# Start-up path of a fused cross-attention and expert-FFN kernel: constant-load semaphores split, bulk weight loads and scratch clears moved to another DMA queue, activation tables loaded early

A Trainium2 kernel in raw Bass, reviewed for correctness before it was run.

## The reference

~~~python
import numpy as np
import jax
import jax.numpy as jnp
def _softmax(x, axis=-1):
    return jax.nn.softmax(x, axis=axis)
def _gelu(x):
    return jax.nn.gelu(x, approximate=True)
def _silu(x):
    return jax.nn.silu(x)
def _sigmoid(x):
    return jax.nn.sigmoid(x)
def _layernorm(x, axis=-1, eps=1e-05):
    m = jnp.mean(x, axis=axis, keepdims=True)
    v = jnp.var(x, axis=axis, keepdims=True)
    return (x - m) / jnp.sqrt(v + eps)
def _scatter_add(tgt, idx, src, axis=0):
    return tgt.at[idx].add(src)
def _segment_sum(src, seg, n):
    return jax.ops.segment_sum(src, seg, n)
kernel_name = 'mk_xattn_ffn_d1_seqx_r8_6a6c9f'
def setup_inputs(seed: int=0):
    np.random.seed(seed)
    _w = jnp.asarray
    def _rec_inputs():
        import jax
        import jax.numpy as jnp
        _rk = jax.random.key(seed)
        x = -0.0003929 + 0.9999 * jax.random.normal(jax.random.fold_in(_rk, 1), (16, 256, 128), jnp.float32)
        _lenS = 256 - jax.random.randint(jax.random.fold_in(_rk, 7), (16,), 0, max(1, 256 // 4) + 1, jnp.int32)
        _lenS2 = 1601 - jax.random.randint(jax.random.fold_in(_rk, 8), (16,), 0, max(1, 1601 // 4) + 1, jnp.int32)
        _ctx_1024P = jax.random.normal(jax.random.fold_in(_rk, 11), (16, 16, 128), jnp.float32)
        _ctx_1024c = jax.random.dirichlet(jax.random.fold_in(_rk, 511), 0.3 * jnp.ones((16,), jnp.float32), (16, 1601))
        _ctx_1024t = jnp.einsum('bsk,bkd->bsd', _ctx_1024c, _ctx_1024P)
        _ctx_1024t = _ctx_1024t * jax.lax.rsqrt(jnp.mean(jnp.square(_ctx_1024t)) + 1e-12) * 0.953939
        ctx_1024 = 2.81802e-05 + 1.00001 * (_ctx_1024t + 0.3 * jax.random.normal(jax.random.fold_in(_rk, 611), (16, 1601, 128), jnp.float32))
        _validS = jnp.arange(256)[None, :] < _lenS[:, None]
        _validS2 = jnp.arange(1601)[None, :] < _lenS2[:, None]
        _causal = jnp.tril(jnp.ones((256, 256), dtype=bool))
        mask_BxS2_ik0 = jnp.where(jnp.broadcast_to(_validS2[:, :], (16, 1601)), 0, 1).astype(jnp.int32)
        return (x, ctx_1024, mask_BxS2_ik0)
    x, ctx_1024, mask_BxS2_ik0 = _rec_inputs()
    def _L0_xattn_setup():
        import jax, jax.numpy as jnp
        import numpy as np
        D = 128
        NEG = -1000000000.0
        key = jax.random.key(seed)
        ks = jax.random.split(key, 9)
        B, Lq, Lk, d = (8, 256, 256, D)
        s = 1.0 / np.sqrt(d)
        return {'hm_tokens': jax.random.normal(ks[0], (B, Lq, d), jnp.float32), 'text_tokens': jax.random.normal(ks[1], (B, Lk, d), jnp.float32), 'text_mask': jax.random.randint(ks[2], (B, Lk), 0, 2, jnp.int32), 'Wq': jax.random.normal(ks[3], (d, d), jnp.float32) * s, 'bq': jnp.zeros((d,), jnp.float32), 'Wk': jax.random.normal(ks[4], (d, d), jnp.float32) * s, 'bk': jnp.zeros((d,), jnp.float32), 'Wv': jax.random.normal(ks[5], (d, d), jnp.float32) * s, 'bv': jnp.zeros((d,), jnp.float32)}
    _L0_xattn_all = _L0_xattn_setup()
    _L0_xattn_in = {k: v for k, v in _L0_xattn_all.items() if k in ('Wq', 'bq', 'Wk', 'bk', 'Wv', 'bv')}
    del _L0_xattn_all
    def _L0_ffn_setup():
        import jax, jax.numpy as jnp
        import numpy as np
        DIM = 128
        HIDDEN = 256
        N_EXPERTS = 8
        TOP_K = 2
        EPS = 1e-06
        def rms_norm(x, scale, eps=EPS):
            ms = jnp.mean(jnp.square(x.astype(jnp.float32)), axis=-1, keepdims=True)
            s = scale.astype(jnp.float32) * jax.lax.rsqrt(ms + eps)
            return x * s.astype(x.dtype)
        def moe_linear(xf, ids, W):
            E = W.shape[0]
            out = jnp.zeros((xf.shape[0], W.shape[1]), dtype=xf.dtype)
            for e in range(E):
                out = out + jnp.where((ids == e)[:, None], xf @ W[e].T, 0.0)
            return out
        key = jax.random.key(seed)
        k1, k2, k3, k4 = jax.random.split(key, 4)
        x = jax.random.normal(k1, (4, 512, DIM), dtype=jnp.float32)
        norm_scale = jnp.ones((DIM,), dtype=jnp.float32)
        w_router = jax.random.normal(k2, (N_EXPERTS, DIM), dtype=jnp.float32) / np.sqrt(DIM)
        lim_up = np.sqrt(6.0 / (DIM + 2 * HIDDEN))
        w_up = jax.random.uniform(k3, (N_EXPERTS, 2 * HIDDEN, DIM), dtype=jnp.float32, minval=-lim_up, maxval=lim_up)
        lim_dn = np.sqrt(6.0 / (HIDDEN + DIM))
        w_down = jax.random.uniform(k4, (N_EXPERTS, DIM, HIDDEN), dtype=jnp.float32, minval=-lim_dn, maxval=lim_dn)
        return {'x': x, 'norm_scale': norm_scale, 'w_router': w_router, 'w_up': w_up, 'w_down': w_down}
    _L0_ffn_all = _L0_ffn_setup()
    _L0_ffn_in = {k: v for k, v in _L0_ffn_all.items() if k in ('norm_scale', 'w_router', 'w_up', 'w_down')}
    del _L0_ffn_all
    return {'x': x, 'ctx_1024': ctx_1024, 'mask_BxS2_ik0': mask_BxS2_ik0, 'L0_xattn_Wq': _L0_xattn_in['Wq'], 'L0_xattn_bq': _L0_xattn_in['bq'], 'L0_xattn_Wk': _L0_xattn_in['Wk'], 'L0_xattn_bk': _L0_xattn_in['bk'], 'L0_xattn_Wv': _L0_xattn_in['Wv'], 'L0_xattn_bv': _L0_xattn_in['bv'], 'L0_ffn_norm_scale': _L0_ffn_in['norm_scale'], 'L0_ffn_w_router': _L0_ffn_in['w_router'], 'L0_ffn_w_up': _L0_ffn_in['w_up'], 'L0_ffn_w_down': _L0_ffn_in['w_down']}
def reference(x, ctx_1024, mask_BxS2_ik0, L0_xattn_Wq, L0_xattn_bq, L0_xattn_Wk, L0_xattn_bk, L0_xattn_Wv, L0_xattn_bv, L0_ffn_norm_scale, L0_ffn_w_router, L0_ffn_w_up, L0_ffn_w_down):
    import jax
    import jax.numpy as jnp
    def _L0_xattn_ref(hm_tokens, text_tokens, text_mask, Wq, bq, Wk, bk, Wv, bv):
        import jax, jax.numpy as jnp
        import numpy as np
        D = 128
        NEG = -1000000000.0
        d = hm_tokens.shape[-1]
        Q = hm_tokens @ Wq + bq
        K = text_tokens @ Wk + bk
        V = text_tokens @ Wv + bv
        scores = jnp.einsum('bqd,bkd->bqk', Q, K) / jnp.sqrt(jnp.float32(d))
        scores = jnp.where(text_mask[:, None, :] == 0, jnp.float32(NEG), scores)
        attn = jax.nn.softmax(scores, axis=-1)
        return jnp.einsum('bqk,bkd->bqd', attn, V)
    def _L0_ffn_ref(x, norm_scale, w_router, w_up, w_down):
        import jax, jax.numpy as jnp
        import numpy as np
        DIM = 128
        HIDDEN = 256
        N_EXPERTS = 8
        TOP_K = 2
        EPS = 1e-06
        def rms_norm(x, scale, eps=EPS):
            ms = jnp.mean(jnp.square(x.astype(jnp.float32)), axis=-1, keepdims=True)
            s = scale.astype(jnp.float32) * jax.lax.rsqrt(ms + eps)
            return x * s.astype(x.dtype)
        def moe_linear(xf, ids, W):
            E = W.shape[0]
            out = jnp.zeros((xf.shape[0], W.shape[1]), dtype=xf.dtype)
            for e in range(E):
                out = out + jnp.where((ids == e)[:, None], xf @ W[e].T, 0.0)
            return out
        B, S, D = x.shape
        skip = x
        xn = rms_norm(x, norm_scale)
        scores = (xn @ w_router.T).astype(jnp.float32)
        scores_topk, idx = jax.lax.top_k(scores, TOP_K)
        weights = jax.nn.softmax(scores_topk, axis=-1)
        xf = jnp.broadcast_to(xn[..., None, :], (B, S, TOP_K, D)).reshape(-1, D)
        ids = idx.reshape(-1)
        up = moe_linear(xf, ids, w_up)
        u, gate = jnp.split(up, 2, axis=-1)
        h = u * jax.nn.silu(gate)
        down = moe_linear(h, ids, w_down)
        down = down.reshape(B, S, TOP_K, D)
        out = jnp.sum(down * weights[..., None].astype(down.dtype), axis=-2)
        return out + skip
    x = x + _L0_xattn_ref(_layernorm(x, axis=-1), ctx_1024, mask_BxS2_ik0, L0_xattn_Wq, L0_xattn_bq, L0_xattn_Wk, L0_xattn_bk, L0_xattn_Wv, L0_xattn_bv)
    x = x + _L0_ffn_ref(_layernorm(x, axis=-1), L0_ffn_norm_scale, L0_ffn_w_router, L0_ffn_w_up, L0_ffn_w_down)
    return x
_drawn_inputs = setup_inputs
def setup_inputs(seed=0):
    import zlib
    import numpy as np
    out = dict(_drawn_inputs(seed))
    spreads = {'L0_xattn_bq': (0.0, 0.357),
     'L0_xattn_bk': (0.0, 0.8),
     'L0_xattn_bv': (0.0, 0.1),
     'L0_ffn_norm_scale': (1.0, 0.2)}
    factors = {}
    for name, (base, spread) in spreads.items():
        noise = np.random.default_rng([zlib.crc32(name.encode()), seed]).standard_normal(out[name].shape)
        drawn = base * np.exp(spread * noise) if base else spread * noise
        out[name] = jnp.asarray(drawn.astype(out[name].dtype))
    for name, factor in factors.items():
        out[name] = (out[name] * factor).astype(out[name].dtype)
    return out
~~~

## The kernel before

This version passed the check below.

Parts that the change does not touch are left out, as marked.

~~~python
from contextlib import ExitStack
import concourse.bass as bass
from concourse import mybir
F32 = mybir.dt.float32
I32 = mybir.dt.int32
U32 = mybir.dt.uint32
ALU = mybir.AluOpType
ACT = mybir.ActivationFunctionType
AX = mybir.AxisListType
P = 128
LN_EPS = 1e-5
RMS_EPS = 1e-6
MASKED = -1e30
LOWEST = -3.4e38
BANK = 512
def wait(eng, sem, value):
    if not isinstance(value, int) or value > 0:
        eng.wait_ge(sem, value)
def xattn_moe(nc, x, ctx_rows, ctx_cols, mask, wq, wk_t, wv, bq, bk, bv, norm_scale, w_router_t,
              w_up_t, w_down_t, out):
    B, SQ, D = x.shape
    SK = ctx_rows.shape[1]
    E, _, H2 = w_up_t.shape
    H = H2 // 2
    QT = SQ // P
    UNITS = B * QT
    TOK = B * SQ
    KT = -(-SK // P)
    TAIL = SK - (KT - 1) * P
    GROUPS = -(-KT // 4)
    HC = H // P
    SCALE = float(D) ** -0.5
    assert D == P and QT == 2 and B % 2 == 0 and B >= 6 and GROUPS == 4 and TAIL < P and HC == 2 and E == 8
    PAIRS = B // 2
    RING = 4
    TOP_K = 2
    GROUPS_D = 2
    GU = [UNITS * 5 // 8, UNITS * 3 // 8]
    GB = [TOP_K * n + E for n in GU]
    NB = sum(GB)
    FIRST_UNIT = [0, GU[0]]
    FIRST_BLOCK = [0, GB[0]]
    GOT = 2
    CH = 4
    SB = 2 * CH
    CHUNKS = [n // CH for n in GB]
    READY = GU[0] + 3
    SPLIT = READY // 4
    SCATTERS = [3, 2]
    assert NB % SB == 0 and GB[0] % CH == 0 and CHUNKS[0] % 2 == 0 and 1 < SPLIT < PAIRS
    def batch_part(t):
        return P if t < KT - 1 else TAIL
    x_tiles = x.rearrange("b (t p) d -> b p t d", p=P)
    out_tiles = out.rearrange("b (t p) d -> p (b t) d", p=P)
    rows_in = [nc.dram_tensor(f"rows_in{g}", [GB[g] * P, D], F32, kind="Internal").ap() for g in range(GROUPS_D)]
    rows_out = [nc.dram_tensor(f"rows_out{g}", [GB[g] * P, D], F32, kind="Internal").ap() for g in range(GROUPS_D)]
    mbias_dram = nc.dram_tensor("mbias_dram", [B, SK], F32, kind="Internal").ap()
    st = ExitStack()
    with st:
        def sb(name, shape, dt=F32):
            return st.enter_context(nc.sbuf_tensor(name, shape, dt))
        def sem(name):
            return st.enter_context(nc.semaphore(name))
# ... lines 64 to 66 left out
        wr_sb = sb("wr_sb", [P, E])
        wup_sb = sb("wup_sb", [P, E, H2])
        wdn_sb = sb("wdn_sb", [P, E, HC, D])
        bq_col = sb("bq_col", [P, 1])
        bk_col = sb("bk_col", [P, 1])
# ... lines 72 to 74 left out
        spare = sb("spare", [P, 8])
        minus_half = sb("minus_half", [P, 2])
        iota_i = sb("iota_i", [P, E], I32)
        iota_f = sb("iota_f", [P, E])
        x_in = sb("x_in", [P, 2, QT, D])
        xn1 = sb("xn1", [P, 2, QT, D])
        ctx_sb = sb("ctx_sb", [P, 2, KT, D])
        ctxt_sb = sb("ctxt_sb", [P, 2, SK])
        mask_i = sb("mask_i", [B, SK], I32)
        mbias_rows = sb("mbias_rows", [B, SK])
        mbias = sb("mbias", [P, 2, SK])
        xt_sb = sb("xt_sb", [P, SQ])
        qt_sb = sb("qt_sb", [P, SQ])
        gt_sb = sb("gt_sb", [P, 2, SQ])
        qbk = sb("qbk", [P, 2, QT])
        st1 = sb("st1", [P, QT, 6])
        mv1 = sb("mv1", [P, QT, 2])
        ve1 = sb("ve1", [P, QT])
        rstd1 = sb("rstd1", [P, QT])
        attention = sb("attention", [P, max(2 * (2 * SK + KT * P), UNITS * TOP_K * D)])
        scores = attention[:, 0:2 * SK].rearrange("p (a n) -> p a n", a=2)
        probs = attention[:, 2 * SK:4 * SK].rearrange("p (a n) -> p a n", a=2)
        probs_t = attention[:, 4 * SK:4 * SK + 2 * KT * P].rearrange("p (a n) -> p a n", a=2)
        smax = sb("smax", [P, RING])
        smax2 = sb("smax2", [P, RING])
        ebias = sb("ebias", [P, RING])
        esum = sb("esum", [P, RING])
        rsum = sb("rsum", [P, RING])
        o_t = sb("o_t", [P, 2, P])
        x1 = sb("x1", [P, RING, D])
        st2 = sb("st2", [P, 6])
        mv2 = sb("mv2", [P, 2])
        ve2 = sb("ve2", [P, 2])
        rstd2 = sb("rstd2", [P, 2])
        y = sb("y", [P, 2, D])
        xc = sb("xc", [P, D])
        xn2 = sb("xn2", [P, 2, D])
        xnt = sb("xnt", [P, 2, P])
        logits = sb("logits", [P, E])
        top = sb("top", [P, 8])
        top_i = sb("top_i", [P, 8], U32)
        top_f = sb("top_f", [P, 2, 2])
        sdiff = sb("sdiff", [P, 1])
        e2 = sb("e2", [P, 2, 1])
        den = sb("den", [P, 1])
        hot = sb("hot", [P, TOP_K, UNITS, E])
        gate_all = sb("gate_all", [P, UNITS, TOP_K])
        xn2_all = sb("xn2_all", [P, UNITS, D])
        base_all = sb("base_all", [P, UNITS, D])
        place = sb("place", [P, TOP_K, UNITS], I32)
        ones = sb("ones", [P, P])
        before = sb("before", [P, P])
        zeros = sb("zeros", [P, D])
        keep = [sb(f"keep{g}", [P, E, GU[g]]) for g in range(GROUPS_D)]
        count_i = sb("count_i", [P, GB[0]], I32)
        count_f = sb("count_f", [P, GB[0]])
        rows128 = sb("rows128", [P, GU[0]])
        rank = sb("rank", [P, GU[0] * E])
        total = sb("total", [P, E * GU[0]])
        upto = sb("upto", [P, E * GU[0]])
        filled = sb("filled", [P, E * GU[0]])
        blocks = sb("blocks", [P, E])
        blocks_end = sb("blocks_end", [P, E])
        first = sb("first", [P, E * GU[0]])
        spot = sb("spot", [P, GU[0] * E])
        spot_k = sb("spot_k", [P, TOP_K, GU[0] * E])
        place_f = sb("place_f", [P, TOP_K, GU[0]])
        past = sb("past", [P, GB[0], E])
        owner_f = sb("owner_f", [P, GB[0]])
        owner = sb("owner", [P, NB], I32)
        blk_x = sb("blk_x", [P, 2, CH, D])
        blk_xt = sb("blk_xt", [P, 2, P])
        th = sb("th", [P, 2, H])
        sg = sb("sg", [P, 2, H])
        hid = sb("hid", [P, 2, H])
        hid_t = sb("hid_t", [P, 2, HC * P])
        blk_y = sb("blk_y", [P, 2, CH, D])
        got = attention[:, 0:UNITS * TOP_K * D].rearrange("p (u c d) -> p u c d", u=UNITS, c=TOP_K)
        ps = st.enter_context(nc.psum_tensor("ps", [P, 8, BANK], F32))
        ps_scores = ps[:, 0:4, :].rearrange("p a b -> p (a b)")
        ps_turn = ps[:, 4:6, :]
        ps_o = ps[:, 6, :]
        ps_misc = ps[:, 7, :]
        s_consts = sem("consts_loaded")
        s_experts = sem("experts_loaded")
        s_mbias = [sem(f"mbias_loaded{j}") for j in range(2)]
        s_x = [sem(f"x_loaded{j}") for j in range(2)]
        s_ctx = [sem(f"ctx_loaded{j}") for j in range(2)]
        s_ctxt = [sem(f"ctxt_loaded{j}") for j in range(2)]
        s_mask = sem("mask_loaded")
        s_mrows = sem("mask_bias_made")
        s_mstore = sem("mask_bias_stored")
        s_stored = sem("stored")
        s_cleared = sem("rows_cleared")
        s_blk = [sem(f"block_rows_loaded{j}") for j in range(2)]
        s_ybuf = [sem(f"result_buffer_stored{j}") for j in range(2)]
        s_scat = [sem(f"rows_scattered{g}") for g in range(GROUPS_D)]
        s_got = [sem(f"rows_gathered{n}") for n in range(UNITS // GOT)]
        s_pool = sem("pool_consts_set")
        s_ident = sem("ident_ready")
        s_xb = sem("x_plus_bv_ready")
        s_base = sem("base_ready")
        s_keep = sem("xn2_kept")
        s_zeros = sem("zeros_set")
        s_tables = sem("dispatch_tables_set")
        s_scores = sem("scores_ready")
        s_turned = sem("probs_turned")
        s_pv = sem("pv_done")
        s_attn = sem("attn_ready")
        s_xt = sem("xt_ready")
        s_qt = sem("qt_ready")
        s_gt = sem("gt_ready")
        s_rt = sem("rt_ready")
        s_logits = sem("logits_ready")
        s_rank = sem("rank_ready")
        s_bxt = sem("block_turned")
        s_up = sem("up_ready")
# ... lines 192 to 240 left out
        PLAN_STEPS = 13
# ... lines 242 to 262 left out
                step(0, k)
                if k < 2:
                    slot(PAIRS, k + 1)
                for part in second_group.get(k, ()):
                    part(1)
            with eng.Fori(1, NB // SB - 1) as i:
                for k in range(SB):
                    step(i, k)
            for k in range(SB):
                step(NB // SB - 1, k)
            for k in range(2):
                step(NB // SB, k)
        def shift(i, k, d, n):
            return (i, k + d) if 0 <= k + d < n else (i + (1 if d > 0 else -1), k + d - (n if d > 0 else -n))
        @block.sync
        def _(sp):
            def load(i, j, first=False):
                b = 2 * i + j
                wait(sp, s_xn1, b - 1)
                wait(sp, s_xb, b - 1)
                sp.dma_start(x_in[:, j], x_tiles[b]).then_inc(s_x[j], 16)
                wait(sp, s_scores, QT * (b - 1))
                sp.dma_start(ctxt_sb[:, j], ctx_cols[b]).then_inc(s_ctxt[j], 16)
                if isinstance(i, int) and b == 0:
                    sp.wait_ge(s_mstore, 16)
                wait(sp, s_max, QT * (b - 1))
                sp.dma_start(mbias[:, j], mbias_dram[b].partition_broadcast(P)).then_inc(s_mbias[j], 16)
                wait(sp, s_pv, QT * (b - 1))
                sp.dma_start(ctx_sb[:, j, 0:KT - 1],
                             ctx_rows[b][0:(KT - 1) * P].rearrange("(t p) d -> p t d", p=P)).then_inc(s_ctx[j], 16)
                sp.dma_start(ctx_sb[0:TAIL, j, KT - 1], ctx_rows[b][(KT - 1) * P:SK]).then_inc(s_ctx[j], 16)
            sp.dma_start(mask_i[:], mask).then_inc(s_mask, 16)
            for dst, src in ((wq_sb[:], wq), (wkt_sb[:], wk_t), (bq_col[:], bq), (bk_col[:], bk)):
                sp.dma_start(dst, src).then_inc(s_consts, 16)
            load(0, 0)
            for dst, src in ((wv_sb[:], wv), (wr_sb[:], w_router_t), (bv_rows[:], bv.partition_broadcast(P)),
                             (norm_rows[:], norm_scale.partition_broadcast(P))):
                sp.dma_start(dst, src).then_inc(s_consts, 16)
            load(0, 1)
            sp.dma_start(wup_sb[:], w_up_t.rearrange("e d h -> d e h")).then_inc(s_experts, 16)
            sp.dma_start(wdn_sb[:], w_down_t.rearrange("e (c p) d -> p e c d", p=P)).then_inc(s_experts, 16)
            sp.wait_ge(s_zeros, 1)
            for g in range(GROUPS_D):
                sp.dma_start(rows_in[g].rearrange("(n p) d -> p n d", p=P),
                             zeros[:].unsqueeze(1).broadcast_to([P, GB[g], D])).then_inc(s_cleared, 16)
            with sp.Fori(1, PAIRS) as i:
                load(i, 0)
                load(i, 1)
            in_chunks = [t.rearrange("(c t p) d -> c p t d", t=CH, p=P) for t in rows_in]
            out_chunks = [t.rearrange("(c t p) d -> c p t d", t=CH, p=P) for t in rows_out]
            def load_chunk(c, i, j):
                g = 0 if c < CHUNKS[0] else 1
                wait(sp, s_bxt, CH * (2 * i + j - 1))
                sp.dma_start(blk_x[:, j], in_chunks[g][2 * i + j - g * CHUNKS[0]]).then_inc(s_blk[j], 16)
            def store_chunk(c, i, j):
                g = 0 if c < CHUNKS[0] else 1
                sp.wait_ge(s_y2, CH * (2 * i + j + 1))
                sp.dma_start(out_chunks[g][2 * i + j - g * CHUNKS[0]], blk_y[:, j]).then_inc(s_ybuf[j], 16)
            def chunk_pairs(i, n):
                with sp.Fori(i, n) as i2:
                    for j in range(2):
                        load_chunk(2 * i + 2, i2 + 1, j)
                        store_chunk(2 * i, i2, j)
            sp.wait_ge(s_scat[0], 16 * TOP_K * GU[0])
            for j in range(2):
                load_chunk(j, 0, j)
            LAST, END = CHUNKS[0] // 2, sum(CHUNKS) // 2
            chunk_pairs(0, LAST - 1)
            sp.wait_ge(s_scat[1], 16 * TOP_K * GU[1])
            for j in range(2):
                load_chunk(2 * LAST + j, LAST, j)
                store_chunk(2 * LAST - 2 + j, LAST - 1, j)
            chunk_pairs(LAST, END - 1)
            for j in range(2):
                store_chunk(2 * END - 2 + j, END - 1, j)
            for u in range(0, UNITS, 4):
                sp.wait_ge(s_final, u + 4)
                sp.dma_start(out_tiles[:, u:u + 4], base_all[:, u:u + 4]).then_inc(s_stored, 16)
            sp.wait_ge(s_stored, 16 * UNITS // 4)
        N_CONSTS = 8 * 16
        @block.gpsimd
        def _(pool):
            def make_xb(i, j):
                b = 2 * i + j
                pool.wait_ge(s_x[j], 16 * (i + 1))
                wait(pool, s_base, QT * (b - 1))
                wait(pool, s_xn2, QT * (b - 1))
                for t in range(QT):
                    last = pool.tensor_tensor(x1[:, 2 * j + t], x_in[:, j, t], bv_rows[:], ALU.add)
                last.then_inc(s_xb, 1)
            def rstd_of_x(i, j):
                pool.wait_ge(s_ve1, 2 * i + j + 1)
                wait(pool, s_xn1, 2 * i + j)
                pool.tensor_tensor(rstd1[:], ve1[:], minus_half[:], ALU.pow).then_inc(s_rs1, 1)
            def slot_first(i, k):
                u = 4 * i + k
                if is_unit(u - 2):
                    pool.wait_ge(s_y, u - 1)
                    pool.tensor_tensor(base_all[:, bass.ds(u - 2, 1)],
                                       x1[:, (k - 2) % 4:(k - 2) % 4 + 1], y[:, (k - 2) % 2:(k - 2) % 2 + 1],
                                       ALU.add).then_inc(s_base, 1)
                if k % 2 == 1 and is_unit(u + 3):
                    rstd_of_x(i + 1, k // 2)
                if k == 3 and is_unit(u + 1):
                    make_xb(i + 1, 0)
                if k == 1 and is_unit(u):
                    make_xb(i, 1)
            def slot_second(i, k):
                u = 4 * i + k
                if is_unit(u - 1):
                    pool.wait_ge(s_ve2, u)
                    wait(pool, s_xn2, u - 1)
                    pool.tensor_tensor(rstd2[:], ve2[:], minus_half[:], ALU.pow).then_inc(s_rs2, 1)
            def scatter(g, n):
                u, c = FIRST_UNIT[g] + n // TOP_K, n % TOP_K
                if n == 0:
                    pool.wait_ge(s_cleared, 16 * GROUPS_D)
                    pool.wait_ge(s_place, g + 1)
                    pool.wait_ge(s_keep, FIRST_UNIT[g] + GU[g])
                pool.indirect_dma_start(rows_in[g], bass.IndirectOffsetOnAxis(ap=place[:, c, u:u + 1], axis=0),
                                        xn2_all[:, u], None).then_inc(s_scat[g], 16)
            pool.memset(zeros[:], 0.0).then_inc(s_zeros, 1)
            pool.memset(ident[:], 0.0).then_inc(s_pool, 1)
            pool.memset(minus_half[:], -0.5).then_inc(s_pool, 1)
            pool.iota(iota_i[:], pattern=[[1, E]], base=0, channel_multiplier=0).then_inc(s_pool, 1)
            pool.wait_ge(s_pool, 3)
            pool.affine_select(out=ident[:], in_=ident[:], compare_op=ALU.not_equal, fill=1.0, base=0,
                               pattern=[[-1, P]], channel_multiplier=1).then_inc(s_ident, 1)
# ... lines 391 to 393 left out
            pool.memset(ones[:], 1.0).then_inc(s_tables, 1)
            for g in range(GROUPS_D):
                pool.memset(keep[g][:], 1.0).then_inc(s_tables, 1)
            pool.iota(count_i[:], pattern=[[1, GB[0]]], base=0, channel_multiplier=0).then_inc(s_tables, 1)
            pool.wait_ge(s_tables, 4)
            for g in range(GROUPS_D):
                pool.memset(keep[g][:, :, 0:1], 0.0).then_inc(s_tables, 1)
            pool.affine_select(out=before[:], in_=ones[:], compare_op=ALU.is_gt, fill=0.0, base=0,
# ... lines 402 to 404 left out
            pool.tensor_scalar(rows128[:], count_f[:, 0:GU[0]], float(P), None, ALU.mult).then_inc(s_tables, 1)
            pool.wait_ge(s_consts, N_CONSTS)
            make_xb(0, 0)
            for k in range(4):
# ... lines 409 to 412 left out
                    slot_first(i, k)
                    slot_second(i, k)
            def scatters(sent, n):
                end = min(sent + n, TOP_K * GU[0])
                for n in range(sent, end):
                    scatter(0, n)
                return end
            sent = 0
            for i in range(SPLIT, PAIRS + 1):
                for k in range(4):
                    slot_first(i, k)
                    if READY < 4 * i + k:
                        sent = scatters(sent, SCATTERS[0])
                    slot_second(i, k)
                    if READY <= 4 * i + k < UNITS:
                        sent = scatters(sent, SCATTERS[1])
            assert sent == TOP_K * GU[0]
            for n in range(TOP_K * GU[1]):
                scatter(1, n)
            for u in range(UNITS):
                g = 0 if u < GU[0] else 1
                if u == FIRST_UNIT[g]:
                    for j in range(2):
                        pool.wait_ge(s_ybuf[j], 16 * sum(CHUNKS[:g + 1]) // 2)
                if u == 0:
                    pool.wait_ge(s_exp, UNITS)
                    pool.wait_ge(s_turned, GROUPS * UNITS)
                    pool.wait_ge(s_pv, UNITS)
                for c in range(TOP_K):
                    pool.indirect_dma_start(got[:, u, c], None, rows_out[g],
                                            bass.IndirectOffsetOnAxis(ap=place[:, c, u:u + 1], axis=0)).then_inc(s_got[u // GOT], 16)
        @block.scalar
        def _(act):
            act.wait_ge(s_mrows, 1)
            act.dma_start(mbias_dram, mbias_rows[:]).then_inc(s_mstore, 16)
            act.wait_ge(s_consts, N_CONSTS)
            def prep_xt(i, j):
                b = 2 * i + j
                act.wait_ge(s_xt, b + 1)
                wait(act, s_qt, b)
                act.activation(xt_sb[:], ps_misc[:, 0:SQ], ACT.Copy).then_inc(s_xtc, 1)
            def prep_qt(i, j):
                b = 2 * i + j
                act.wait_ge(s_qt, b + 1)
                wait(act, s_gt, b)
                act.activation(qt_sb[:], ps_misc[:, 0:SQ], ACT.Identity, bias=bq_col[:]).then_inc(s_qtc, 1)
            def exp_unit(i, k):
                u = 4 * i + k
                act.wait_ge(s_ebias, u + 1)
                wait(act, s_turned, GROUPS * (u - 1))
                wait(act, s_rsum, u - 3)
                act.activation(probs[:, k % 2], scores[:, k % 2], ACT.Exp, bias=ebias[:, k:k + 1], scale=SCALE,
                               accum_out=esum[:, k:k + 1]).then_inc(s_exp, 1)
            def slot(i, k):
                u = 4 * i + k
                nxt = (i, k // 2 + 1) if k < 2 else (i + 1, 0)
                prep = k % 2 == 0 and is_unit(u + 2)
                if prep:
                    prep_xt(*nxt)
                if is_unit(u):
                    wait(act, s_pv, u - 1)
                    for g in range(GROUPS - 1):
                        if g == 2 and prep:
                            prep_qt(*nxt)
                        act.wait_ge(s_turned, GROUPS * u + g + 1)
                        act.activation(probs_t[:, k % 2, g * BANK:(g + 1) * BANK], ps_turn[:, g % 2],
                                       ACT.Copy).then_inc(s_pt_act, 1)
                if is_unit(u + 1):
                    exp_unit(*((i, k + 1) if k < 3 else (i + 1, 0)))
                if is_unit(u):
                    act.wait_ge(s_pv, u + 1)
                    wait(act, s_attn, u - 1)
                    act.activation(o_t[:, k % 2], ps_o[:, 0:P], ACT.Copy).then_inc(s_ot, 1)
                if is_unit(u - 2):
                    act.wait_ge(s_sd, u - 1)
                    wait(act, s_gates, u - 3)
                    act.activation(e2[:, (k - 2) % 2], sdiff[:], ACT.Exp).then_inc(s_e2, 1)
                if is_unit(u - 1):
                    act.wait_ge(s_rt, u)
                    wait(act, s_logits, u - 2)
                    act.activation(xnt[:, (k - 1) % 2], ps_misc[:, 0:P], ACT.Copy).then_inc(s_rtc, 1)
                    act.activation(xn2_all[:, bass.ds(u - 1, 1)], xn2[:, (k - 1) % 2:(k - 1) % 2 + 1],
                                   ACT.Copy).then_inc(s_keep, 1)
            prep_xt(0, 0)
            prep_qt(0, 0)
            exp_unit(0, 0)
            def block_xt(i, k):
                m = SB * i + k
                act.wait_ge(s_bxt, m + 1)
                wait(act, s_up, m - 1)
                act.activation(blk_xt[:, k % 2], ps[:, 0, 0:P], ACT.Copy).then_inc(s_bxc, 1)
            def step(i, k):
                m = SB * i + k
                if is_block(m + 1):
                    block_xt(*shift(i, k, 1, SB))
                if is_block(m):
                    act.wait_ge(s_up, m + 1)
                    wait(act, s_sg, m - 1)
                    act.activation(th[:, k % 2], ps[:, 2 + k % 2, H:H2], ACT.Tanh, scale=0.5).then_inc(s_th, 1)
                if is_block(m - 1):
                    act.wait_ge(s_ht, m)
                    wait(act, s_down, m - 2)
                    act.activation(hid_t[:, (k - 1) % 2], ps[:, 4 + (k - 1) % 2, 0:HC * P], ACT.Copy).then_inc(s_htc, 1)
            run(act, slot, lambda: None, lambda: block_xt(0, 0), step, {})
        @block.vector
        def _(dve):
            def take_waits(n):
                dve.memset(spare[:, n:n + 1], 0.0)
            def ln1_stats(i, j):
                dve.wait_ge(s_x[j], 16 * (i + 1))
                for t in range(QT):
                    last = dve.bn_stats(st1[:, t], x_in[:, j, t])
                last.then_inc(s_st1, 1)
            def ln1_moments(i, j):
                dve.wait_ge(s_st1, 2 * i + j + 1)
                take_waits(0)
                for t in range(QT):
                    last = dve.bn_aggr(mv1[:, t], st1[:, t])
                last.then_inc(s_mv1, 1)
            def ln1_var(i, j):
# ... lines 533 to 724 left out
            ln1(0, 1)
            dve.wait_ge(s_consts, N_CONSTS)
            planned = [0]
            def then(instruction):
# ... lines 729 to 744 left out
            def plan_blocks(g):
                shape = [P, E, GU[g]]
                then(dve.tensor_tensor(by_expert(filled, g), by_expert(upto, g)[:, :, GU[g] - 1:GU[g]].broadcast_to(shape),
                                       rows128[:, 0:GU[g]].unsqueeze(1).broadcast_to(shape), ALU.is_gt))
                then(dve.tensor_reduce(blocks[:], by_expert(filled, g), AX.X, ALU.add))
                then(dve.tensor_tensor_scan(blocks_end[:], ones[:, 0:E], blocks[:], 0.0, ALU.mult, ALU.add))
                then(dve.tensor_tensor(blocks[:], blocks_end[:], blocks[:], ALU.subtract))
            def plan_owners(g):
                then(dve.tensor_tensor(past[:, 0:GB[g]], blocks_end[:].unsqueeze(1).broadcast_to([P, GB[g], E]),
                                       count_f[:, 0:GB[g]].unsqueeze(2).broadcast_to([P, GB[g], E]), ALU.is_le))
                then(dve.tensor_reduce(owner_f[:, 0:GB[g]], past[:, 0:GB[g]], AX.X, ALU.add))
                dve.tensor_scalar(owner[:, FIRST_BLOCK[g]:FIRST_BLOCK[g] + GB[g]], owner_f[:, 0:GB[g]], E - 1.0, None,
                                  ALU.min).then_inc(s_owner, 1)
            def plan_places(g):
                us = slice(FIRST_UNIT[g], FIRST_UNIT[g] + GU[g])
                then(dve.tensor_tensor(flat(first, g), flat(upto, g), flat(total, g), ALU.subtract))
                then(dve.scalar_tensor_tensor(by_expert(first, g), blocks[:].unsqueeze(2).broadcast_to([P, E, GU[g]]), float(P),
                                              by_expert(first, g), ALU.mult, ALU.add))
                then(dve.tensor_tensor(by_unit(spot, g), by_unit(rank, g), by_expert(first, g).rearrange("p e u -> p u e"),
# ... lines 764 to 771 left out
            plan = [plan_ranks, plan_blocks, plan_places, plan_owners]
            def first_group():
                dve.wait_ge(s_tables, 9)
                for part in plan:
                    part(0)
            def step(i, k):
                m = SB * i + k
                if is_block(m):
                    dve.wait_ge(s_th, m + 1)
                    dve.scalar_tensor_tensor(sg[:, k % 2], th[:, k % 2], 1.0, ps[:, 2 + k % 2, H:H2], ALU.add,
                                             ALU.mult).then_inc(s_sg, 1)
                    dve.wait_ge(s_sg, m + 1)
                    wait(dve, s_ht, m - 1)
                    dve.scalar_tensor_tensor(hid[:, k % 2], sg[:, k % 2], 0.5, ps[:, 2 + k % 2, 0:H], ALU.mult,
                                             ALU.mult).then_inc(s_h, 1)
                if is_block(m - 2):
                    i2, k2 = shift(i, k, -2, SB)
                    dve.wait_ge(s_down, m - 1)
                    if k2 % CH == 0:
                        wait(dve, s_ybuf[k2 // CH], 16 * i2)
                    dve.tensor_copy(blk_y[:, k2 // CH, k2 % CH], ps[:, (6, 1)[k % 2], 0:D]).then_inc(s_y2, 1)
            run(dve, slot, first_group, lambda: None, step, {3: [plan_ranks], 4: [plan_blocks], 5: [plan_places], 6: [plan_owners]})
            assert planned[0] == GROUPS_D * PLAN_STEPS
            dve.wait_ge(s_base, UNITS)
            for u in range(UNITS):
                dve.wait_ge(s_got[u // GOT], 16 * TOP_K * GOT)
                dve.scalar_tensor_tensor(base_all[:, u], got[:, u, 0], gate_all[:, u, 0:1], base_all[:, u], ALU.mult,
                                         ALU.add).then_inc(s_part, 1)
                dve.wait_ge(s_part, u + 1)
                dve.scalar_tensor_tensor(base_all[:, u], got[:, u, 1], gate_all[:, u, 1:2], base_all[:, u], ALU.mult,
                                         ALU.add).then_inc(s_final, 1)
        @block.tensor
        def _(pe):
            pe.wait_ge(s_consts, N_CONSTS)
            pe.wait_ge(s_ident, 1)
            def prep_xt(i, j, routed):
                b = 2 * i + j
                pe.wait_ge(s_xn1, b + 1)
                wait(pe, s_lg, routed)
                wait(pe, s_qbk, b)
                for t in range(QT):
                    last = pe.transpose(ps_misc[:, t * P:(t + 1) * P], xn1[:, j, t], ident[:])
                last.then_inc(s_xt, 1)
            def prep_qt(i, j):
                b = 2 * i + j
                pe.wait_ge(s_xtc, b + 1)
                pe.matmul(ps_misc[:, 0:SQ], wq_sb[:], xt_sb[:], start=True, stop=True).then_inc(s_qt, 1)
            def prep_gt(i, j):
                b = 2 * i + j
                pe.wait_ge(s_qtc, b + 1)
                pe.matmul(ps_misc[:, 0:SQ], wkt_sb[:], qt_sb[:], start=True, stop=True)
                for t in range(QT):
                    last = pe.matmul(ps_misc[:, SQ + t:SQ + t + 1], qt_sb[:, t * P:(t + 1) * P], bk_col[:],
                                     start=True, stop=True)
                last.then_inc(s_gt, 1)
            def score(i, k):
                u = 4 * i + k
                j = k // 2
                pe.wait_ge(s_gtc, 2 * i + j + 1)
                pe.wait_ge(s_ctxt[j], 16 * (i + 1))
                wait(pe, s_max, u)
                for c in range(0, SK, BANK):
                    n = min(BANK, SK - c)
                    last = pe.matmul(ps_scores[:, c:c + n], gt_sb[:, j, (k % 2) * P:(k % 2 + 1) * P],
                                     ctxt_sb[:, j, c:c + n], start=True, stop=True)
                last.then_inc(s_scores, 1)
            def turn(i, k, g):
# ... lines 839 to 872 left out
                if is_unit(u - 1):
                    pe.wait_ge(s_ot, u)
                    pe.matmul(ps_o[:, 0:D], o_t[:, (k - 1) % 2], wv_sb[:], start=True, stop=True).then_inc(s_attn, 1)
                if is_unit(u - 2):
                    pe.wait_ge(s_rtc, u - 1)
                    pe.matmul(ps_misc[:, 0:E], xnt[:, (k - 2) % 2], wr_sb[:], start=True, stop=True).then_inc(s_logits, 1)
                if prep:
                    prep_xt(*nxt, u - 1)
                if is_unit(u):
                    turn(i, k, 0)
                    turn(i, k, 1)
                    times_ctx(i, k, 0)
                if prep:
                    prep_qt(*nxt)
                if is_unit(u):
                    turn(i, k, 2)
                    times_ctx(i, k, 1)
                if prep:
                    prep_gt(*nxt)
                if is_unit(u):
                    turn(i, k, 3)
                    times_ctx(i, k, 2)
                    times_ctx(i, k, 3)
                if is_unit(u - 1):
                    pe.wait_ge(s_xn2, u)
                    wait(pe, s_lg, u - 1)
                    if prep:
                        pe.wait_ge(s_qbk, 2 * nxt[0] + nxt[1] + 1)
                    pe.transpose(ps_misc[:, 0:P], xn2[:, (k - 1) % 2], ident[:]).then_inc(s_rt, 1)
            prep_xt(0, 0, 0)
            prep_qt(0, 0)
            prep_gt(0, 0)
            score(0, 0)
            def rank_rows(g):
                units = FIRST_UNIT[g] + GU[g]
                pe.wait_ge(s_gates, units)
                pe.wait_ge(s_lg, min(units + 1, UNITS))
                pe.wait_ge(s_rtc, min(units + 2, UNITS))
                for n, table in enumerate((before, ones)):
                    for c in range(TOP_K):
                        rows = hot[:, c, FIRST_UNIT[g]:units].rearrange("p u e -> p (u e)")
                        last = pe.matmul(ps_misc[:, n * GU[g] * E:(n + 1) * GU[g] * E], table[:], rows, start=c == 0,
                                         stop=c == TOP_K - 1)
                last.then_inc(s_rank, 1)
                if g == 0:
                    pe.wait_ge(s_plan, 1)
            def turn_block(i, k):
                m = SB * i + k
                if k % CH == 0:
                    pe.wait_ge(s_blk[k // CH], 16 * (i + 1))
                wait(pe, s_bxc, m)
                pe.transpose(ps[:, 0, 0:P], blk_x[:, k // CH, k % CH], ident[:]).then_inc(s_bxt, 1)
            owner_regs = [pe.alloc_register(f"owner{k}") for k in range(SB)]
            def load_owner(i, k):
                pe.load([owner_regs[k]], owner[0:1, bass.ds(SB * i + k, 1)])
            def expert(k):
                return pe.snap(owner_regs[k], min_val=0, max_val=E - 1)
            def step(i, k):
                m = SB * i + k
                if k == 1 and not isinstance(i, int):
                    pe.wait_ge(s_owner, GROUPS_D)
                if is_block(m + 1):
                    turn_block(*shift(i, k, 1, SB))
                if is_block(m):
                    e = expert(k)
                    pe.wait_ge(s_bxc, m + 1)
                    wait(pe, s_h, m - 1)
                    pe.matmul(ps[:, 2 + k % 2], blk_xt[:, k % 2], wup_sb[:, bass.ds(e, 1)].rearrange("p a h -> p (a h)"),
                              start=True, stop=True).then_inc(s_up, 1)
                    if is_block(m + 1):
# ... lines 943 to 950 left out
                if is_block(m - 2):
# ... lines 952 to 954 left out
                    for c in range(HC):
                        last = pe.matmul(ps[:, (6, 1)[k % 2], 0:D], hid_t[:, k % 2, c * P:(c + 1) * P],
                                         wdn_sb[:, bass.ds(e, 1), c].rearrange("p a d -> p (a d)"),
                                         start=c == 0, stop=c == HC - 1)
                    last.then_inc(s_down, 1)
            def before_steps():
                pe.wait_ge(s_experts, 32)
                pe.wait_ge(s_max, UNITS)
                pe.wait_ge(s_pt_dve, UNITS)
# ... lines 964 to 968 left out
def kernel(x, ctx_1024, mask_BxS2_ik0, L0_xattn_Wq, L0_xattn_bq, L0_xattn_Wk, L0_xattn_bk, L0_xattn_Wv,
# ... lines 970 to 975 left out
    arrays = {
# ... lines 977 to 987 left out
        "w_router_t": turned(L0_ffn_w_router, 1, 0),
        "w_up_t": turned(L0_ffn_w_up, 0, 2, 1),
        "w_down_t": turned(L0_ffn_w_down, 0, 2, 1),
    }
    nc = bacc.Bacc("TRN2", target_bir_lowering=False, num_devices=1)
    aps = [nc.dram_tensor(n, a.shape, mybir.dt.from_np(a.dtype), kind="ExternalInput").ap() for n, a in arrays.items()]
    out = nc.dram_tensor("out", arrays["x"].shape, F32, kind="ExternalOutput").ap()
# ... lines 995 to 998 left out
~~~

## The change

The change shortens the start of the kernel. The query and key constants get a semaphore of their own, so TensorE and ScalarE can begin the first batch without waiting for the value, router, bias-row and norm constants. The expert weights and the clearing of the dispatch rows move from the sync queue to the scalar queue, behind the first exponential, so the sync engine reaches its context-loading loop sooner. A one-column `ACT.Exp` on a scratch tile runs early so that the table load is off the critical path.

~~~diff
--- before.py
+++ after.py
@@ -107,8 +107,9 @@
         ve2 = sb("ve2", [P, 2])
         rstd2 = sb("rstd2", [P, 2])
         y = sb("y", [P, 2, D])
         xc = sb("xc", [P, D])
+        warm = sb("warm", [P, 1])
         xn2 = sb("xn2", [P, 2, D])
         xnt = sb("xnt", [P, 2, P])
         logits = sb("logits", [P, E])
         top = sb("top", [P, 8])
@@ -154,9 +155,10 @@
         ps_scores = ps[:, 0:4, :].rearrange("p a b -> p (a b)")
         ps_turn = ps[:, 4:6, :]
         ps_o = ps[:, 6, :]
         ps_misc = ps[:, 7, :]
-        s_consts = sem("consts_loaded")
+        s_consts_qk = sem("query_key_consts_loaded")
+        s_consts = sem("other_consts_loaded")
         s_experts = sem("experts_loaded")
         s_mbias = [sem(f"mbias_loaded{j}") for j in range(2)]
         s_x = [sem(f"x_loaded{j}") for j in range(2)]
         s_ctx = [sem(f"ctx_loaded{j}") for j in range(2)]
@@ -292,20 +294,14 @@
                              ctx_rows[b][0:(KT - 1) * P].rearrange("(t p) d -> p t d", p=P)).then_inc(s_ctx[j], 16)
                 sp.dma_start(ctx_sb[0:TAIL, j, KT - 1], ctx_rows[b][(KT - 1) * P:SK]).then_inc(s_ctx[j], 16)
             sp.dma_start(mask_i[:], mask).then_inc(s_mask, 16)
             for dst, src in ((wq_sb[:], wq), (wkt_sb[:], wk_t), (bq_col[:], bq), (bk_col[:], bk)):
-                sp.dma_start(dst, src).then_inc(s_consts, 16)
+                sp.dma_start(dst, src).then_inc(s_consts_qk, 16)
             load(0, 0)
             for dst, src in ((wv_sb[:], wv), (wr_sb[:], w_router_t), (bv_rows[:], bv.partition_broadcast(P)),
                              (norm_rows[:], norm_scale.partition_broadcast(P))):
                 sp.dma_start(dst, src).then_inc(s_consts, 16)
             load(0, 1)
-            sp.dma_start(wup_sb[:], w_up_t.rearrange("e d h -> d e h")).then_inc(s_experts, 16)
-            sp.dma_start(wdn_sb[:], w_down_t.rearrange("e (c p) d -> p e c d", p=P)).then_inc(s_experts, 16)
-            sp.wait_ge(s_zeros, 1)
-            for g in range(GROUPS_D):
-                sp.dma_start(rows_in[g].rearrange("(n p) d -> p n d", p=P),
-                             zeros[:].unsqueeze(1).broadcast_to([P, GB[g], D])).then_inc(s_cleared, 16)
             with sp.Fori(1, PAIRS) as i:
                 load(i, 0)
                 load(i, 1)
             in_chunks = [t.rearrange("(c t p) d -> c p t d", t=CH, p=P) for t in rows_in]
@@ -338,9 +334,9 @@
             for u in range(0, UNITS, 4):
                 sp.wait_ge(s_final, u + 4)
                 sp.dma_start(out_tiles[:, u:u + 4], base_all[:, u:u + 4]).then_inc(s_stored, 16)
             sp.wait_ge(s_stored, 16 * UNITS // 4)
-        N_CONSTS = 8 * 16
+        N_CONSTS = 4 * 16
         @block.gpsimd
         def _(pool):
             def make_xb(i, j):
                 b = 2 * i + j
@@ -442,11 +438,13 @@
                     pool.indirect_dma_start(got[:, u, c], None, rows_out[g],
                                             bass.IndirectOffsetOnAxis(ap=place[:, c, u:u + 1], axis=0)).then_inc(s_got[u // GOT], 16)
         @block.scalar
         def _(act):
+            act.wait_ge(s_pool, 3)
+            act.activation(warm[:], minus_half[:, 0:1], ACT.Exp)
             act.wait_ge(s_mrows, 1)
             act.dma_start(mbias_dram, mbias_rows[:]).then_inc(s_mstore, 16)
-            act.wait_ge(s_consts, N_CONSTS)
+            act.wait_ge(s_consts_qk, N_CONSTS)
             def prep_xt(i, j):
                 b = 2 * i + j
                 act.wait_ge(s_xt, b + 1)
                 wait(act, s_qt, b)
@@ -495,8 +493,14 @@
                                    ACT.Copy).then_inc(s_keep, 1)
             prep_xt(0, 0)
             prep_qt(0, 0)
             exp_unit(0, 0)
+            act.dma_start(wup_sb[:], w_up_t.rearrange("e d h -> d e h")).then_inc(s_experts, 16)
+            act.dma_start(wdn_sb[:], w_down_t.rearrange("e (c p) d -> p e c d", p=P)).then_inc(s_experts, 16)
+            act.wait_ge(s_zeros, 1)
+            for g in range(GROUPS_D):
+                act.dma_start(rows_in[g].rearrange("(n p) d -> p n d", p=P),
+                              zeros[:].unsqueeze(1).broadcast_to([P, GB[g], D])).then_inc(s_cleared, 16)
             def block_xt(i, k):
                 m = SB * i + k
                 act.wait_ge(s_bxt, m + 1)
                 wait(act, s_up, m - 1)
@@ -801,9 +805,9 @@
                 dve.scalar_tensor_tensor(base_all[:, u], got[:, u, 1], gate_all[:, u, 1:2], base_all[:, u], ALU.mult,
                                          ALU.add).then_inc(s_final, 1)
         @block.tensor
         def _(pe):
-            pe.wait_ge(s_consts, N_CONSTS)
+            pe.wait_ge(s_consts_qk, N_CONSTS)
             pe.wait_ge(s_ident, 1)
             def prep_xt(i, j, routed):
                 b = 2 * i + j
                 pe.wait_ge(s_xn1, b + 1)
@@ -902,8 +906,9 @@
             prep_xt(0, 0, 0)
             prep_qt(0, 0)
             prep_gt(0, 0)
             score(0, 0)
+            pe.wait_ge(s_consts, N_CONSTS)
             def rank_rows(g):
                 units = FIRST_UNIT[g] + GU[g]
                 pe.wait_ge(s_gates, units)
                 pe.wait_ge(s_lg, min(units + 1, UNITS))
~~~

## The check

The check is the build for the chip, then a run in the instruction-level simulator with its race detector on. The run must end, and the outputs must be finite and agree with the reference within bounds. The ways it can end:

A. it passes
B. a data race: two accesses to the same memory (SBUF, PSUM or DRAM) that nothing orders, a PSUM bank conflict among them
C. a semaphore race: a wait that different increments can meet, or an increment or clear that is not ordered with a wait and can change what the wait sees
D. deadlock or hang: instructions wait on each other for ever, whether the build finds the cycle, the simulator stops, or the run times out
E. NaN or inf turns up in an output or on the way
F. wrong values: finite, but they differ from the reference by more than the check allows
G. a read of memory that was never written or still holds another tile's data, or an access out of bounds
H. the build refuses the kernel: no space, an operand or instruction that the hardware rules do not allow, or a check of the builder such as low-precision accumulation
I. the chip stops the program with an error

## The review, before the run

**Constant semaphores (highest risk).** `s_consts_qk` gets four DMAs (`wq_sb`, `wkt_sb`, `bq_col`, `bk_col`), which is 64. `s_consts` gets four (`wv_sb`, `wr_sb`, `bv_rows`, `norm_rows`), also 64. `N_CONSTS = 4 * 16` equals the total of each, so no wait can be met by a partial mix of DMAs. The Trainium skill's DMA page says only the full count means the data has landed, and every visible wait asks for the full count.

Readers, one by one:
- PE prologue: `prep_qt` reads `wq_sb`; `prep_gt` reads `wkt_sb` and `bk_col`; `score` reads no constant. All are covered by `pe.wait_ge(s_consts_qk, N_CONSTS)`. `ident` keeps its own wait.
- PE main part: `wv_sb` (at `is_unit(u - 1)`) and `wr_sb` (at `is_unit(u - 2)`) are read only in slots. Those follow the new `pe.wait_ge(s_consts, N_CONSTS)` after `score(0, 0)`.
- ACT: the only constant it reads is `bq_col`, in `prep_qt`, covered by `s_consts_qk`.
- Pool: `make_xb` reads `bv_rows` after `pool.wait_ge(s_consts, N_CONSTS)`.
- DVE: it still waits on `s_consts` after `ln1(0, 1)`. `norm_rows` is in that group. Nothing shown makes DVE read a query or key constant; `qbk` comes from PSUM.

No constant is overwritten later, so there is no write-after-read side.

**Deadlock at start.** SP blocks in `load(0, 0)` on `s_mstore`. ACT issues that store after `s_pool >= 3` and `s_mrows`. Pool's first four instructions wait on nothing, and three of them raise `s_pool`. DVE makes `s_mrows` from the mask, which SP loads first. PE's later wait needs constants that SP issues after `load(0, 0)`, which does not depend on PE: for `b` of 0 and 1 every guarded count is zero or negative, so `wait` emits nothing. There is no cycle.

**Moved DMAs.** ACT issues them after `exp_unit(0, 0)`, whose inputs come from `load(0, 0)`, DVE and PE's `score(0, 0)`. None of that chain needs `s_experts` or `s_cleared`.
- Two expert DMAs give 32, matching `pe.wait_ge(s_experts, 32)` in `before_steps`, ahead of any use of `wup_sb` or `wdn_sb`.
- Two clears give 32, matching `16 * GROUPS_D` in `scatter` at `n == 0` of each group. Scatter writes to `rows_in` therefore follow the clears.
- SP reads `rows_in` only after `s_scat[g]` reaches its total, and Pool issued those scatters after its `s_cleared` wait. SP never waited on `s_cleared` before either, so moving the queue loses no ordering.
- The source `zeros` is guarded by `act.wait_ge(s_zeros, 1)` and never rewritten.
- Descriptors: UNITS is 32, GU is [20, 12] and GB is [48, 32]. The larger clear has 128 × 48 = 6144 runs of 512 bytes, about 384 per engine.
- Plain copies without a cast are legal on the scalar queue, which already stored `mbias_dram`.

**SP loop entered earlier.** Each load in `Fori(1, PAIRS)` keeps its own guards (`s_xn1`, `s_xb`, `s_scores`, `s_max`, `s_pv`). The dropped `s_zeros` wait protected only the clears.

**Warm-up activation.** It reads `minus_half[:, 0:1]` after `s_pool >= 3`. The three increments are the `ident` memset, the `minus_half` memset and the iota, so the column is written. `warm` has one writer and no reader. Exp(-0.5) is finite. The default-bias form is already used for `e2`.

**Space.** `warm` adds four bytes per partition, and one semaphore is added. The large buffers total roughly 170 to 180 KiB, below the usable limit. PSUM use is unchanged.

**Numerics.** No arithmetic feeding the output changed.

**Least trusted place.** The omitted DVE lines: a hard-coded `s_consts` count of 128 there would now hang. The shown code uses `N_CONSTS` everywhere.

Chances: A 93%, B 2.5%, C 1%, D 1.5%, E 0.3%, F 0.5%, G 0.5%, H 0.5%, I 0.2%.

Forecast: A

## The result

The version passed the check.

## Which parts matter

Each of these was run through the same check:

- the change without its part at lines 302 to 307 (from `sp.dma_start(wup_sb[:], w_up_t.rearrange("e d h -> d e h")).then_inc(s`) of the kernel before: failed with a data race ("RaceCondition: Single-core race (core 0) / WRITE(wup_sb) without proper synchronization with prior op WRITE(wup_sb) that updates experts_loaded to 16, but this WRITE only waited on experts_loaded >= 0. Both are SDMA packets (numbered per (queue, engine) ring, over the whole run, in the order their producers registered them): prior is packets on HWDGE queue of SP (qSPDynamicHW) engines 0,1,2,3,4,5,6,7,8,9,10,11,12,13,14,15 (#19 on engine 0); current is packets on HWDGE queue of Activation (qActDynamicHW) engines 0,1,2,3,4,5,6,7,8,9,10,11,12,13,14,15 (#1 o")
- the change without its part at lines 499 to 499 (from `def block_xt(i, k):`) of the kernel before: deadlocked ("DeadlockException: Deadlock detected! / simulate(): machine quiescent with 9 timeline(s) still parked — deadlock: /   core 0 I-103: parked on SemWait { wait: SyncWait { sync_type: semaphore, id: 147, ant_name: Some("pv_done"), wait_mode: sem_ge_reg, wait_value: None, wait_reg: Some("SP_tmp_88") }, receive_overhead_ns: 0 }")

## Why

The change holds because the moved transfers keep one issuer each and the split semaphores keep exact totals.

**One issuer for the bulk transfers.** ACT issues the four moved DMAs after `exp_unit(0, 0)`. `s_experts` ends at 32, which `pe.wait_ge(s_experts, 32)` in `before_steps` asks for. `s_cleared` ends at 32, which `pool.wait_ge(s_cleared, 16 * GROUPS_D)` asks for.

The two part-runs show that the removal and the addition need each other. With the SP copies left in as well, two queues wrote `wup_sb` and the run stopped on a data race: the ACT write "only waited on experts_loaded >= 0". ACT has no wait on `s_experts`, so nothing orders it after SP's write. Four DMAs would also have raised each semaphore to 64 against waits for 32. A clear could then have landed after the scatters began; the run stopped before showing that.

With the ACT copies left out, nothing raises `s_cleared` or `s_experts`, and the run deadlocked. Pool meets the gap at a countable place: `READY` is 20 + 3 = 23 and `SPLIT` is 5. Its first `scatter(0, 0)` comes at `i = 5`, `k = 3`, after `slot_second`, and waits there for 32. The later `slot_first` and `slot_second` calls, which raise `s_base`, `s_rs2`, `s_xb` and `s_rs1`, lie behind that wait.

The parked instruction in the message is SP's, inside `sp.Fori(1, PAIRS)`, in the `s_pv` wait of `load`. PE raises `s_pv`. In PE's slots, `pe.wait_ge(s_xn2, u)` depends on the second normalisation, which needs Pool's `rstd2`. So SP most likely waits for PE, PE for DVE and Pool, and Pool for clears that no engine issues. This is a missing producer, not a cycle. The message gives only one of nine parked timelines and no wait value, so the middle of the chain is inferred.

**No cycle through ACT.** In code order ACT does the warm-up, the `mbias_dram` store, the first preparations and `exp_unit(0, 0)`, and then the moved DMAs. Nothing before the DMAs needs expert weights or cleared rows. The clears also wait for `s_zeros`, which Pool's first instruction raises. Had ACT been made to wait on `s_cleared` before issuing them, it would have hung (not run).

**Split constants.** Each semaphore receives four DMAs, 64 in all, and `N_CONSTS` is `4 * 16`. A full count therefore names all four transfers of its group. Had `N_CONSTS` stayed at 128, no wait for it on either could have been met (not run). PE's prologue reads `wq_sb`, `wkt_sb` and `bk_col`, and ACT reads `bq_col`; all are in the first group. In the printed code PE reads `wv_sb` and `wr_sb` only in slots, after `pe.wait_ge(s_consts, N_CONSTS)`.

**Earlier entry into the SP loop.** Every reload still carries its own waits, such as `wait(sp, s_pv, QT * (b - 1))`. At `b = 2` they ask for 1 on `s_xn1` and `s_xb` and 2 on the others, which covers all of batch 0, so slot 0 is not overwritten early.

**Warm-up.** `minus_half` is written before `s_pool` reaches 3, and `warm` has no reader.

**Not settled.** No run left out the new PE wait, the split or the warm-up alone. PE's slots also depend on DVE and Pool work that waits on `s_consts`, so whether the new PE wait is strictly needed is open. No gain in speed is shown.

## On a chip

The pass does not show that the early `ACT.Exp` hides the table load on a chip: the Trainium skill's page "ScalarE: Activation LUTs" describes table loads placed by the compiler back end, and no run here timed it. Nor does it show a bandwidth gain from the scalar queue, since the skill's DMA page says DMAs from all issuing engines share the same 16 engines. The ordering itself rests on full completion counts in the code, which that page also gives as the rule; a chip run is not run.

## The review in hindsight

The review forecast a pass and was right. The deciding step was "Moved DMAs": it matched two expert DMAs to `pe.wait_ge(s_experts, 32)` and two clears to `16 * GROUPS_D`, and found that nothing ACT does before them needs either. The two part-runs bear on just that place: a second issuer raced, and no issuer hung.

The constants section also matched totals and readers, which the pass supports as a whole. The review correctly kept its doubt for the DVE lines that are not printed. It did not work out how far the pipeline would get without the clears, but the forecast did not need that.

## What to carry to other kernels

When DMAs move from one engine's queue to another, check that the old issue is gone and the new one is present: in the runs above, two issuers gave a write-write race and none gave a deadlock. The deadlock message may name an engine that never waits on the missing semaphore, so trace back to the wait whose producer is absent. When one DMA semaphore is split in two, recount each total and check that every reader waits on the group that loads what it reads, since only the full count means the data has landed.
